# A change to a kernel

A Trainium2 kernel in raw Bass. Each change is traced through the code before it is run; then its result is given, and at the end why.

## The inputs

From the reference program:

~~~python
kernel_name = 'mk_flamingo_gated_d1_seqx_r2_4460f4'
~~~

The reference program's inputs, by name, type and shape:

~~~text
x: float32 [4, 1024, 512]
ctx_1024: float32 [4, 1024, 512]
g_xattn: float32 [1]
g_ffn: float32 [1]
L0_ffn_w_gate: float32 [1536, 512]
L0_ffn_w_up: float32 [1536, 512]
L0_ffn_w_down: float32 [512, 1536]
~~~

## The kernel

This version passes the check below. Parts that the changes do not touch are left out, as marked.

~~~python
from contextlib import ExitStack
import concourse.bass as bass
import numpy as np
from concourse import mybir
ALU = mybir.AluOpType
ACT = mybir.ActivationFunctionType
AX = mybir.AxisListType
F32 = mybir.dt.float32
F32R = mybir.dt.float32r
F16 = mybir.dt.float16
I16 = mybir.dt.int16
U16 = mybir.dt.uint16
RMAX = bass.bass_isa.ReduceOp.max
B, T, H, NH, HD, I = 4, 1024, 512, 16, 32, 1536
N = B * T
NT = N // 128
OT = I // 128
CC = H // 128
NCH = N // 512
MAGIC = 12582912.0
QMAX = 32767.0
SCALE = float(np.float32(1.0) / np.sqrt(np.float32(HD)))
# ... lines 23 to 70 stand in the diff
        self.hf, self.s = hf, s = g // 8, g % 8
        self.p, self.qc = p, qc = hf // 2, hf % 2
        w = 8 * qc + s
        self.inside = 0 <= hf < NHALF
        m = g + 8 + LEAD
        self.hm, self.im = m // 8, m % 8
        self.maxima = 0 <= self.hm < NHALF
        self.out = hf - 1 if s == 3 and 1 <= hf <= NHALF else None
        self.turn = None
        if w == 8 and 0 <= p and p + 2 < NQ:
            self.turn = (p + 2, 0)
        elif w == 0 and 0 <= p and p + 1 < NQ:
# ... lines 83 to 89 stand in the diff
            k = (0, 2, 6, 8, 10, 14).index(w)
            self.rope = (p + 2, k // 3, k % 3)
        elif -10 <= g <= -5:
            self.rope = (1, (g + 10) // 3, (g + 10) % 3)
        self.add = hf - 1 if s == 4 and 1 <= hf < NHALF else None
        self.norm = []
        if w >= 8 and 2 <= p + 3 < NQ:
# ... lines 97 to 114 left out
        if w >= 13 and 0 <= p < NQ:
            self.stats = (p, 0, w - 13)
        elif 5 <= w < 8 and 1 <= p <= NQ:
            self.stats = (p - 1, 1, w - 5)
        self.ln2 = []
# ... lines 120 to 134 stand in the diff
                if i + 1 + j < len(steps):
# ... lines 136 to 141 stand in the diff
        if st.maxima:
            uses += [("max", st.hm, 2 * st.im), ("max", st.hm, 2 * st.im + 1)]
        if st.out is not None:
            uses.append(("out", st.out))
        if st.turn is not None:
            uses.append(("turn", *st.turn))
        uses += [j for j in st.side if j[0] == "wturn"]
# ... lines 149 to 159 left out
def w_no(m, k):
    return 12 * m + k + 1
class Arena:
    def __init__(self, nc):
        self.nc, self.at, self.end = nc, (nc.sbuf_base + 63) // 64 * 64, nc.sbuf_usable_end // 64 * 64
# ... lines 165 to 170 left out
class Kernel:
    def __init__(self, nc, ctx, x, ctx_in, gx, gf, wg, wu, wd, cos_d, sin_d, id_d, bias_d, out):
# ... lines 173 to 183 left out
        self.wt_d = [[nc.dram_tensor(f"wt{m}{j}_scratch", (128, OT, H), F16).ap() for j in range(2)] for m in range(3)]
        self.quad = quad = [ctx.enter_context(nc.psum_tensor(f"quad{i}", [128, 1024], F32)) for i in range(4)]
        self.score = [quad[2][:, 0:512], quad[2][:, 512:1024]]
        self.num, self.den = quad[3][:, 0:512], quad[3][:, 512:1024]
        A = Arena(nc)
        self.ident = A("ident", [128, 128], F32)
# ... lines 190 to 202 left out
        self.wmx = A("wmx", [128, 12], F32)
# ... lines 204 to 212 left out
        self.QA = [A(f"QA{i}", [128, 2 * T], F32R) for i in range(4)]
        self.KA = [A(f"KA{i}", [128, 2 * T], F32R) for i in range(4)]
        self.Pb = [A(f"P{i}", [128, 4, 512], F32) for i in range(NP)]
        self.Ps = [A(f"Ps{i}", [128, 4, 512], F32) for i in range(2)]
# ... lines 217 to 225 stand in the diff
        self.rmn = A("rmn", [128, 8, 4], F32)
        self.ya = [A(f"ya{i}", [128, 8], F32) for i in range(4)]
        self.wsc = A("wsc", [128, 12 * 16], F32)
        self.wrc = A("wrc", [128, 12 * 16], F32)
# ... lines 230 to 236 stand in the diff
        self.xn = A("xn", [128, 8, 128], F32)
        self.t1 = [A(f"t1{i}", [128, 8, 128], F32) for i in range(2)]
        self.t2 = A("t2", [128, 8, 128], F32)
        self.hi = [A(f"hi{i}", [128, T], F32R) for i in range(2)]
        self.lo = [A(f"lo{i}", [128, T], F32R) for i in range(2)]
        gq_at = A.end - 2 * OT * N
        self.gq = nc.alloc_sbuf_tensor_at("gq", [128, OT, N], I16, offset=gq_at)
        A.at = early
        self.Wg = [A(f"Wg{i}", [128, OT, H], F16) for i in range(2)]
        self.xf = [A(f"xf{i}", [128, H], F32) for i in range(NXF)]
        A.at = start
# ... lines 248 to 259 left out
        A.at = gt_at
        self.Wd = [A(f"Wd{i}", [128, OT, H], F16) for i in range(2)]
        assert A.at <= gq_at
        A.at = start
        self.uf = [A(f"uf{i}", [128, GW], F32) for i in range(NUF)]
        self.uq = [A(f"uq{i}", [128, GW], I16) for i in range(NUQ)]
        self.oh = [A(f"oh{i}", [128, OT, 512], F16) for i in range(2)]
        self.ol = [A(f"ol{i}", [128, OT, 512], F16) for i in range(2)]
# ... lines 268 to 273 stand in the diff
            return ctx.enter_context(nc.semaphore(name))
        self.d_id, self.d_g, self.d_cs, self.d_bias = sem("d_id"), sem("d_g"), sem("d_cs"), sem("d_bias")
        self.d_cg = [sem(f"d_cg{i}") for i in range(3)]
        self.d_xg = [sem(f"d_xg{i}") for i in range(4)]
        self.d_xl = [sem(f"d_xl{i}") for i in range(NXL)]
        self.d_st = [sem(f"d_st{i}") for i in range(8)]
        self.d_crow = [sem(f"d_crow{i}") for i in range(2)]
        self.d_x2s = sem("d_x2s")
        self.d_wl = [sem(f"d_wl{i}") for i in range(NWL)]
        self.d_wh = [[sem(f"d_wh{i}{j}") for j in range(2)] for i in range(2)]
# ... lines 284 to 293 left out
        self.pe_tden, self.pe_tnum, self.pe_wturn = sem("pe_tden"), sem("pe_tnum"), sem("pe_wturn")
# ... lines 295 to 297 left out
        self.a_num, self.a_den, self.a_wh = sem("a_num"), sem("a_den"), sem("a_wh")
# ... lines 299 to 302 left out
        self.v_rope0, self.v_lo, self.v_max, self.v_cm, self.v_row = sem("v_rope0"), sem("v_lo"), sem("v_max"), sem("v_cm"), sem("v_row")
        self.v_rec, self.v_x2, self.v_x2b = sem("v_rec"), sem("v_x2"), sem("v_x2b")
        self.v_sum, self.v_st2, self.v_mv2, self.v_r2 = sem("v_sum"), sem("v_st2"), sem("v_mv2"), sem("v_r2")
        self.v_wmax, self.v_wsc, self.v_wmul, self.v_wrnd = sem("v_wmax"), sem("v_wsc"), sem("v_wmul"), sem("v_wrnd")
        self.v_wl, self.v_xc, self.v_xq, self.v_xlo = sem("v_wl"), sem("v_xc"), sem("v_xq"), sem("v_xlo")
        self.v_mx, self.v_sgq, self.v_gab, self.v_gmax = sem("v_mx"), sem("v_sgq"), sem("v_gab"), sem("v_gmax")
        self.v_g2, self.v_q, self.v_pab, self.v_pmax = sem("v_g2"), sem("v_q"), sem("v_pab"), sem("v_pmax")
# ... lines 310 to 313 left out
        self.g_wq, self.g_wall, self.g_red = sem("g_wq"), sem("g_wall"), sem("g_red")
    def bank(self, use, half):
        return self.quad[UNIT[use] % 2][:, 512 * half:512 * half + 512]
    def bank_release(self, use, half):
        n = UNIT[use] - 2
        while n >= 0:
# ... lines 320 to 324 left out
            if kind == "turn":
                return self.v_lo, turn_no(*a, half)
            if half == 0:
# ... lines 328 to 333 stand in the diff
        return self.w_in[2][128 * (k // 3):128 * (k // 3) + 128, 512 * (k % 3):512 * (k % 3) + 512]
# ... lines 335 to 338 left out
QS = {n: k for k, n in enumerate(
    ("sx", "rx", "fg", "fu", "gv", "sg", "gr", "rg", "f2", "g2v", "s2", "g2r", "r2",
# ... lines 341 to 349 left out
    for step in range(1, 49):
# ... lines 351 to 365 left out
def sync_program(e, K):
# ... lines 367 to 380 left out
    def stack(p, h):
# ... lines 382 to 398 left out
        for i in range(2):
            b = 16 * i + 4 * (p % 4) + h
# ... lines 401 to 421 stand in the diff
                dst, src = K.wt_d[m][i][:, n, :], K.wh[n % 2][i][:, :]
            else:
                ct, pc = n // 3, n % 3
                dst = K.wt_d[m][i][:, 4 * pc:4 * pc + 4, 128 * ct:128 * ct + 128]
                src = K.wh[n % 2][i][:, :].rearrange("p (a n) -> p a n", a=4)
            if i == 0:
                e.wait_ge(K.a_wh, w_no(m, n))
            else:
                e.wait_ge(K.v_wl, w_no(m, n))
            e.dma_start(dst, src).then_inc(K.d_wh[n % 2][i], 16)
# ... lines 432 to 456 left out
    for st in STEPS:
# ... lines 458 to 473 left out
        if st.ffn_loads:
            for h in range(2):
                for i in range(2):
                    e.wait_ge(K.d_wh[h][i], 16 * 6)
# ... lines 478 to 483 left out
        for job in st.side:
            if job[0] == "load":
# ... lines 486 to 493 stand in the diff
        k = (12 * cp + ot) if dst_d is K.gate_d else 48 + 4 * ot + cp
        e.wait_ge(K.a_ev, k + 1)
        e.dma_start(dst_d[ot, :, 1024 * cp:1024 * cp + 1024], K.ev[k % NEV][:, :]).then_inc(K.d_ev[k % NEV], 16)
    def load_wu(ot):
        if ot == 0:
            e.wait_ge(K.pe_prj, 36)
# ... lines 500 to 506 stand in the diff
            e.dma_start(K.Wu[ot % 2][i][:, 0, :], K.wt_d[1][i][:, ot, :]).then_inc(K.d_Wu[ot % 2], 16)
    for n in range(NXF):
# ... lines 509 to 514 stand in the diff
            if cp < 3 and ot < 8:
                load_x(8 * cp + 8 + ot)
    def load_gate(n):
        cp, ot = n % 4, n // 4
        k = 12 * cp + ot
# ... lines 520 to 522 left out
        e.dma_start(K.gt[n % NGT][:, :], K.gate_d[ot, :, GW * cp:GW * cp + GW]).then_inc(K.d_gt[n % NGT], 16)
    load_gate(0)
    load_gate(1)
    for ot in range(OT):
        if ot + 1 < OT:
            load_wu(ot + 1)
        for cp in range(4):
            store_projection((ot, cp), K.up_d)
            for n in GATE_PLAN[4 * ot + cp]:
                if n + 2 < 48:
# ... lines 533 to 538 stand in the diff
        n = uf_uses[0]
# ... lines 540 to 549 left out
        ch, ot = TODO[n]
# ... lines 551 to 586 left out
def tensor_program(e, K):
    ident = K.ident[:, :]
    def turn(p, w):
        use = ("turn", p, w)
        for half in range(2):
# ... lines 592 to 598 left out
            for i in range(4):
                mm = e.transpose(K.bank(use, half)[:, 128 * i:128 * i + 128], K.t1[w][:, 4 * half + i, :], ident)
            mm.then_inc(K.pe_turn, 1)
    def row_max(hm, u):
        p, qc, h, qt = hm // 2, hm % 2, u // 4, u % 4
# ... lines 604 to 606 left out
        use = ("max", hm, u)
        if qc == 0 and u % 4 == 0:
            e.wait_ge(K.d_st[2 * k + a], 128 * (p // 2) + 128)
        for c in range(2):
            if c == 0 or K.bank_release(use, 1) != K.bank_release(use, 0):
                e.wait_ge(*K.bank_release(use, c))
            mm = e.matmul(K.bank(use, c), K.QA[k][0:98, q0:q0 + 128], K.KA[k][0:98, a * T + 512 * c:a * T + 512 * c + 512],
                          start=True, stop=True)
        mm.then_inc(K.pe_max, 1)
    def score(hf, kt, h):
        p, qc, j, a = hf // 2, hf % 2, h // 2, h % 2
        k = 2 * (p % 2) + j
        n = score_no(hf, kt, h)
# ... lines 620 to 628 stand in the diff
    e.wait_ge(K.a_aux, 4)
    e.wait_ge(K.v_aux, 4)
    before = None
    for st in STEPS:
# ... lines 633 to 641 left out
        if before is not None and before.inside:
# ... lines 643 to 646 left out
            for h in range(4):
                mm = e.matmul(K.num[32 * h:32 * h + 32, :], K.cg[p % 3][:, kt, 32 * h:32 * h + 32],
                              K.Pb[before.g % NP][:, h, :], start=kt == 0, stop=kt == 7)
            mm.then_inc(K.pe_pv, 1)
        if st.out is not None:
            hf = st.out
            for half, src, sem, done in ((0, K.denT, K.a_den, K.pe_tden), (1, K.numT, K.a_num, K.pe_tnum)):
                ps = K.bank(("out", hf), half)
                e.wait_ge(*K.bank_release(("out", hf), half))
                e.wait_ge(sem, hf + 1)
                for i in range(4):
                    mm = e.transpose(ps[:, 128 * i:128 * i + 128], src[:, 128 * i:128 * i + 128], ident)
                mm.then_inc(done, 1)
        if st.turn is not None:
# ... lines 661 to 673 stand in the diff
                e.wait_ge(K.a_den, hf)
# ... lines 675 to 678 left out
            for h in range(4):
                mm = e.matmul(K.den[32 * h:32 * h + 32, :], K.ones[:, :], K.Ps[n % 2][:, h, :], start=n == 0, stop=n == 3)
# ... lines 681 to 693 stand in the diff
        mm.then_inc(K.pe_tx, 1)
    def project(k, W, wslot, cp, nq, between):
        z = k % nq
        for h in range(2):
            c0 = 1024 * cp + 512 * h
# ... lines 699 to 703 left out
            if k < 48:
                e.wait_ge(K.v_xlo, c0 // 128 + 4)
            terms = [(W[0], K.x_hi, c) for c in range(CC)] + [(W[0], K.x_lo, c) for c in range(CC)] + [(W[1], K.x_hi, c) for c in range(CC)]
            for n, (w_, x_, c) in enumerate(terms):
                mm = e.matmul(K.quad[z][:, 512 * h:512 * h + 512], w_[:, wslot, 128 * c:128 * c + 128], x_[:, c, c0:c0 + 512],
                              start=n == 0, stop=n == 11)
        mm.then_inc(K.pe_prj, 1)
    for n in range(4):
        turn_x(n)
    e.wait_ge(K.d_Wg, 32)
# ... lines 714 to 721 stand in the diff
            project(48 + 4 * ot + cp, K.Wu[ot % 2], 0, cp, 4, ())
    for ch in range(NCH):
        k = ch % 2
        for i in range(4):
            n = 4 * ch + i
            z = n % 8
            ps = K.quad[z // 2][:, 512 * (z % 2):512 * (z % 2) + 512]
# ... lines 729 to 735 left out
            for ot in range(OT):
                if i == 0:
                    e.wait_ge(K.v_ol, OT * ch + ot + 1)
                for o, r in ((K.oh, 0), (K.ol, 0), (K.oh, 1)):
                    mm = e.matmul(ps, o[k][:, ot, sl], K.Wd[r][:, ot, :], start=m == 0, stop=m == 3 * OT - 1)
                    m += 1
            mm.then_inc(K.pe_down, 1)
def scalar_program(e, K):
# ... lines 744 to 761 left out
    def exponent(hf, kt, h):
# ... lines 763 to 765 left out
        if h == 0 and n >= NP:
            m = n - NP
            e.wait_ge(K.pe_pv, m + 1)
            if m // 2 < 4 * (NHALF - 1):
                e.wait_ge(K.g_sum, m // 2 + 1)
# ... lines 771 to 776 stand in the diff
    for i in range(4):
        e.activation(K.QA[i][96:128, :], K.half[96:128, 0:1].to_broadcast([32, 2 * T]), ACT.Copy, scale=0.0, bias=1.0).then_inc(K.a_aux, 1)
    e.wait_ge(K.d_bias, 16)
    e.activation(K.biasr[:, :], K.Pb[NP - 1][0:32, 0:2, :].rearrange("p a n -> p (a n)"), ACT.Copy).then_inc(K.a_bias, 1)
# ... lines 781 to 784 left out
    for st in STEPS:
# ... lines 786 to 793 left out
        if st.den_out is not None:
# ... lines 795 to 798 left out
            e.activation(K.denT[:, :], K.den, ACT.Copy).then_inc(K.a_den, 1)
# ... lines 800 to 802 left out
        if st.turn is not None:
            turned(*st.turn, 0)
# ... lines 805 to 820 stand in the diff
        if k >= NEV:
            e.wait_ge(K.v_mx, k - NEV + 1)
            e.wait_ge(K.d_ev[k % NEV], 16 * (k // NEV))
        e.activation(K.ev[k % NEV][:, :], K.quad[k % nq][:, :], ACT.Copy).then_inc(K.a_ev, 1)
    e.wait_ge(K.d_x2s, 16 * NQ)
    for n in range(4):
        high_x(n)
    for cp in range(4):
        for ot in range(OT):
            if cp == ot == 0:
# ... lines 831 to 838 stand in the diff
    def sigmoid(n, i):
# ... lines 840 to 843 left out
        e.activation(K.sgm[n % NSG][:, :], view(n), ACT.Sigmoid, scale=sg).then_inc(K.a_sig, 1)
    e.wait_ge(K.v_q, Q_NO["g_r"])
    for ot in range(OT):
        for cp in range(4):
# ... lines 848 to 860 left out
    first, beside = g2_tail()
# ... lines 862 to 887 left out
        ch, ot = TODO[n]
# ... lines 889 to 897 left out
def vector_program(e, K):
    def row_stats(m):
        e.wait_ge(K.d_xl[m % NXL], 16 * (m // NXL) + 16)
        e.bn_stats(K.st1[m % 2][:, :], K.xl[m % NXL][:, :]).then_inc(K.v_st1, 1)
        e.wait_ge(K.v_st1, m + 1)
        e.bn_aggr(K.mv1[:, m, :], K.st1[m % 2][:, :]).then_inc(K.v_mv1, 1)
# ... lines 904 to 916 left out
    def layer_norm(job):
        what, n = job
        if what == "stat":
            row_stats(n)
        elif what == "r0":
            deviation_0(K.nwt, K.mv1, n, K.v_mv1, 8 * n + 8, K.v_r1, 6 * n)
        elif what == "r1":
            deviation_1(K.nwt, n, K.g_pow1, K.v_r1, 6 * n)
        elif what == "r2":
            deviation_2(K.nwt, K.rs1, n, K.v_r1, 6 * n)
            e.wait_ge(K.v_r1, 6 * n + 5)
            c = slice(8 * n, 8 * n + 8)
            e.scalar_tensor_tensor(K.nm1[:, c], K.mv1[:, c, 0], -1.0, K.rs1[:, c], ALU.mult, ALU.mult).then_inc(K.v_r1, 1)
    def row_max(hm, u):
        cm = K.cm[hm % 2]
        e.wait_ge(K.pe_max, max_no(hm, u))
        if u == 0:
# ... lines 934 to 946 stand in the diff
        if p > 0 and w == 0 and half == 0:
            for h in range(4):
                e.wait_ge(K.d_st[4 * ((p - 1) % 2) + h], 128 * ((p - 1) // 2) + 128)
        e.tensor_tensor(K.lo[w][:, c], K.bank(("turn", p, w), half), K.hi[w][:, c], ALU.subtract).then_inc(K.v_lo, 1)
    def centre_x(n):
# ... lines 952 to 954 left out
        e.tensor_scalar(K.xf[n % NXF][:, :], K.xf[n % NXF][:, :], K.mv2[:, n, 0:1], K.rs2[:, n:n + 1], ALU.subtract, ALU.mult).then_inc(K.v_xc, 1)
    for i in range(4):
# ... lines 957 to 965 stand in the diff
    cb = K.cos[:, :, :].unsqueeze(2).to_broadcast([128, 8, 4, HD])
    sb = K.sin[:, :, :].unsqueeze(2).to_broadcast([128, 8, 4, HD])
    e.wait_ge(K.d_cs, 32)
    e.wait_ge(K.a_xn, 8)
    e.tensor_tensor(o1, v, cb, ALU.mult).then_inc(K.v_rope0, 1)
    e.wait_ge(K.g_rope, 1)
    e.tensor_tensor(o2[:, :, :, 0:16], v[:, :, :, 16:32], sb[:, :, :, 0:16], ALU.mult).then_inc(K.v_rope0, 1)
    e.tensor_tensor(o2[:, :, :, 16:32], v[:, :, :, 0:16], sb[:, :, :, 16:32], ALU.mult).then_inc(K.v_rope0, 1)
    e.wait_ge(K.v_rope0, 3)
    e.tensor_tensor(K.t1[0][:, :, :], K.t1[0][:, :, :], K.t2[:, :, :], ALU.add).then_inc(K.v_rope0, 1)
# ... lines 976 to 978 left out
    def weight_now(job):
        what, m = job[:2]
# ... lines 981 to 991 stand in the diff
            e.tensor_scalar(K.wsc[:, :], K.wsc[:, :], 1.0 / 7.0, 1e-12, ALU.mult, ALU.max).then_inc(K.v_wsc, 1)
            e.wait_ge(K.v_wsc, 6 * m + 1)
            e.reciprocal(K.wrc[:, :], K.wsc[:, :]).then_inc(K.v_wsc, 1)
            e.tensor_reduce(wm[:, 4 * m:4 * m + 1], K.wsc[:, :], AX.X, ALU.max).then_inc(K.v_wsc, 1)
        elif what == "wnorm":
            e.wait_ge(K.g_wall, m + 1)
            e.tensor_scalar(wm[:, 4 * m + 2:4 * m + 3], wm[:, 4 * m + 1:4 * m + 2], 1.0 / 256.0, None, ALU.mult).then_inc(K.v_wsc, 1)
            e.wait_ge(K.v_wsc, 6 * m + 4)
# ... lines 1000 to 1022 stand in the diff
        base = 9 * b
        if stage == "a":
            e.wait_ge(K.v_st2, stats_no(4 * b + 3))
            e.tensor_reduce(ya[0][:, :], K.rmx[:, :, :], AX.X, ALU.max).then_inc(K.v_mv2, 1)
            e.tensor_reduce(ya[1][:, :], K.rmn[:, :, :], AX.X, ALU.min).then_inc(K.v_mv2, 1)
# ... lines 1028 to 1043 left out
    for st in STEPS:
# ... lines 1045 to 1047 left out
        if st.out is not None:
            hf = st.out
            p, qc = hf // 2, hf % 2
# ... lines 1051 to 1061 left out
            e.tensor_tensor(y.rearrange("p i (h d) -> p i h d", d=HD), num, K.rdn[:, :, :].unsqueeze(3).to_broadcast([128, 4, 4, HD]),
                            ALU.mult).then_inc(K.v_x2, 1)
            if hf == NHALF - 1:
                e.wait_ge(K.v_x2, hf + 1)
                e.tensor_tensor(y, y, K.xg[p % 4][:, 4 * qc:4 * qc + 4, :], ALU.add).then_inc(K.v_x2b, 1)
        if st.turn is not None:
# ... lines 1068 to 1075 stand in the diff
            layer_norm_2(b, stage)
        if st.ffn_loads:
            for n in range(NXF):
                centre_x(n)
# ... lines 1080 to 1085 stand in the diff
            n = st.sum[1]
            e.wait_ge(K.a_exp, score_no(st.hf, st.s, 3))
            e.wait_ge(K.pe_den, 4 * st.hf + n - 1)
            e.tensor_tensor(K.Ps[n % 2][:, :, :], K.Pb[(st.g - 1) % NP][:, :, :], K.Pb[st.g % NP][:, :, :], ALU.add).then_inc(K.v_sum, 1)
        if st.stats is not None:
            p, qc, part = st.stats
# ... lines 1092 to 1104 left out
    sc = {n: K.scalar(k) for n, k in QS.items()}
# ... lines 1106 to 1111 left out
    def quant_scale(b, f, names, ops):
        v, s, r0, r = (sc[n] for n in names)
        e.tensor_scalar(v, b, f, 1.0 / QMAX, ALU.mult, ALU.mult).then_inc(K.v_q, 1)
        e.wait_ge(K.v_q, Q_NO[ops[0]])
        e.tensor_scalar(s, v, 1e-12, None, ALU.max).then_inc(K.v_q, 1)
        e.wait_ge(K.v_q, Q_NO[ops[1]])
        e.reciprocal(r0, s).then_inc(K.v_q, 1)
        e.wait_ge(K.v_q, Q_NO[ops[2]])
        e.tensor_tensor(r, r0, f, ALU.mult).then_inc(K.v_q, 1)
    e.wait_ge(K.v_r2, 9 * B)
    b0 = global_max(K.ymax[:, :], "x_row")
    e.tensor_scalar(sc["sx"], b0, 1.0 / QMAX, 1e-12, ALU.mult, ALU.max).then_inc(K.v_q, 1)
# ... lines 1124 to 1137 stand in the diff
    def largest(k, col):
        e.wait_ge(K.a_ev, k + 1)
        e.tensor_reduce(K.mxt[:, col:col + 1], K.ev[k % NEV][:, :], AX.X, ALU.max, apply_absolute_value=True).then_inc(K.v_mx, 1)
# ... lines 1141 to 1150 left out
    for cp in range(4):
        for ot in range(OT):
# ... lines 1153 to 1155 left out
            largest(12 * cp + ot, 4 * ot + cp)
            if cp < 3:
                n = 8 * cp + 8 + ot
                if 1 <= ot < 9:
                    centre_x(n - 1)
# ... lines 1161 to 1166 stand in the diff
    quant_scale(bg, sc["fg"], ("gv", "sg", "gr", "rg"), ("g_v", "g_s", "g_r0"))
    e.tensor_scalar(sc["f2"], sc["sg"], 1.0 / 65536.0, None, ALU.mult).then_inc(K.v_q, 1)
    def view(n):
        return K.gq[:, n // 4, GW * (n % 4):GW * (n % 4) + GW]
    def round_sigmoid(n, i):
        e.wait_ge(K.a_sig, i + 1)
        e.tensor_scalar(K.sgq[n % NSG][:, :], K.sgm[n % NSG][:, :], 65536.0, 65535.0, ALU.mult, ALU.min).then_inc(K.v_sgq, 1)
# ... lines 1174 to 1176 left out
        e.scalar_tensor_tensor(view(n), K.sgq[n % NSG][:, :], sc["r2"], view(n), ALU.mult, ALU.mult).then_inc(K.v_g2, 1)
    for ot in range(OT):
        for cp in range(4):
# ... lines 1180 to 1203 left out
    first, beside = g2_tail()
# ... lines 1205 to 1230 left out
        ch, ot = TODO[n]
# ... lines 1232 to 1237 left out
        ch, ot = TODO[n]
# ... lines 1239 to 1248 left out
    for ch in range(NCH):
        for i in range(4):
# ... lines 1251 to 1255 left out
            ps = K.quad[z // 2][:, 512 * (z % 2):512 * (z % 2) + 512]
# ... lines 1257 to 1260 left out
def gpsimd_program(e, K):
    cb = K.cos[:, :, :].unsqueeze(2).to_broadcast([128, 8, 4, HD])
    sb = K.sin[:, :, :].unsqueeze(2).to_broadcast([128, 8, 4, HD])
    def rope(p, w, part):
        src = K.cg[p % 3] if w else K.xn
# ... lines 1266 to 1278 left out
        elif part == 1:
# ... lines 1280 to 1284 left out
            mm = e.tensor_tensor(o2[:, :, :, 16:32], v[:, :, :, 0:16], sb[:, :, :, 16:32], ALU.mult)
# ... lines 1286 to 1289 left out
        else:
# ... lines 1291 to 1294 left out
            e.tensor_tensor(K.t1[w][:, :, :], K.t1[w][:, :, :], K.t2[:, :, :], ALU.add).then_inc(K.g_rope, 1)
# ... lines 1296 to 1299 left out
    def power(nw, sem, count, out):
        if count == 1 and out is K.g_pow1:
# ... lines 1302 to 1307 stand in the diff
            rope(*st.rope)
        if st.add is not None:
            hf = st.add
            p, qc = hf // 2, hf % 2
            y = K.x2s[:, 4 * qc:4 * qc + 4, :]
            e.wait_ge(K.v_x2, hf + 1)
            e.tensor_tensor(y, y, K.xg[p % 4][:, 4 * qc:4 * qc + 4, :], ALU.add).then_inc(K.g_x2, 1)
        for b, stage in st.ln2:
            if stage == "r0":
                power(K.nwu, K.v_r2, 9 * b + 1, K.g_pow2)
# ... lines 1318 to 1337 stand in the diff
            e.wait_ge(K.a_exp, score_no(hf, st.s, 3))
            if k >= 2:
                e.wait_ge(K.pe_den, k - 1)
# ... lines 1341 to 1346 stand in the diff
    with ExitStack() as ctx:
        K = Kernel(nc, ctx, x, ctx_in, gx, gf, wg, wu, wd, cos_d, sin_d, id_d, bias_d, out)
        block = ctx.enter_context(nc.Block())
        @block.sync
        def _(e):
            sync_program(e, K)
        @block.tensor
        def _(e):
            tensor_program(e, K)
        @block.vector
        def _(e):
            vector_program(e, K)
        @block.scalar
        def _(e):
            scalar_program(e, K)
        @block.gpsimd
        def _(e):
            gpsimd_program(e, K)
_INS = ['x', 'ctx_1024', 'g_xattn', 'g_ffn', 'L0_ffn_w_gate', 'L0_ffn_w_up', 'L0_ffn_w_down']
def constants():
# ... lines 1367 to 1373 left out
    row = slope.astype(np.float32).astype(np.float64)[:, None] * (np.arange(T) - (T - 1))[None, :] / SCALE
# ... lines 1375 to 1379 left out
def kernel(**inputs):
# ... lines 1381 to 1387 left out
    for name, a in {**given, **constants()}.items():
        arrays[f"in_{name}_dram"] = a
        args.append(nc.dram_tensor(f"in_{name}_dram", a.shape, _mybir.dt.from_np(a.dtype), kind="ExternalInput").ap())
    args.append(nc.dram_tensor("out_0_dram", (B, T, H), _mybir.dt.float32, kind="ExternalOutput").ap())
# ... lines 1392 to 1394 left out
~~~

## The check

Each version is built for the chip and then run in the instruction-level simulator with its race detector on. The run must end, and the outputs must be finite and agree with the reference within bounds. A version can fail by a data race, a semaphore race, a deadlock, NaN or inf, wrong values, a read of memory that it has not written, or a refusal by the build. The simulator fills memory that was never written with NaN and refuses most reads of bytes that still belong to an earlier tile.

## Change 1, to the kernel above

~~~diff
--- before.py
+++ after.py
@@ -23,48 +23,56 @@
 NQ = B * NH // 4
 NHALF = 2 * NQ
 LEAD = 3
-NXL, NWL, NWQ, NP = 4, 3, 2, 4
+NXL, NWL, NWQ, NP = 4, 4, 2, 4
 NXF, NEV, GW = 4, 3, 1024
 NGT, NSG = 3, 2
 NUF, NUQ, NXR = 4, 3, 3
 LATE = 14
-def layer_norm_steps(first, last):
-    steps = []
-    for n in range(8 * first, 8 * last + 3):
-        step = []
-        if n < 8 * last:
-            step.append(("load", n))
-        if n >= 8 * first + 3:
-            m = n - 3
-            step.append(("stat", m))
-            if m % 8 == 7:
-                step.append(("r0", m // 8))
-        steps.append(step)
-        if step[-1][0] == "r0":
-            b = step[-1][1]
-            steps += [[], [("r1", b)], [("r2", b)]]
-    return steps
-def weight_steps(m):
-    steps, step = [], []
-    for k in range(14):
-        if k < 12:
-            step.append(("wload", m, k))
-        if k >= 2:
-            step.append(("wmax", m, k - 2))
-        if m < 2 or k % 2 == 1:
-            steps.append(step)
-            step = []
-    steps += [[("wscale", m)], [("wall", m), ("wload", m, 12)], [("wload", m, 13)]]
-    for k in range(14):
-        step = [("wnorm", m)] if k == 0 else []
-        if k + 2 < 12:
-            step.append(("wload", m, 14 + k))
-        if k >= 2:
-            step.append(("wturn", m, k - 2))
-        if k < 12:
-            step.append(("wround", m, k))
-        steps.append(step)
-    return steps
+def layer_norm_jobs():
+    jobs = {}
+    for n in range(8, NT):
+        g = n - 8
+        jobs.setdefault(g, []).append(("load", n))
+        jobs.setdefault(g + 2, []).append(("stat", n))
+        if n % 8 == 7:
+            for j, what in enumerate(("r0", "r1", "r2")):
+                jobs.setdefault(g + 3 + j, []).append((what, n // 8))
+    return jobs
+def gate_weight_jobs():
+    jobs = {}
+    def put(g, *job):
+        jobs.setdefault(g, []).append(job)
+    for k in range(OT):
+        put(32 + 2 * k, "wload", 0, k)
+        put(34 + 2 * k, "wmax", 0, k)
+    put(58, "wscale", 0)
+    put(59, "wall", 0)
+    put(61, "wnorm", 0)
+    for k in range(OT):
+        put(64 + 4 * k, "wload", 0, 12 + k)
+        put(67 + 4 * k, "wround", 0, k)
+        put(68 + 4 * k, "wscaled", 0, k)
+        put(70 + 4 * k, "wturn", 0, k)
+        put(72 + 4 * k, "wstore", 0, k)
+    return jobs
+def other_weight_jobs():
+    jobs = {}
+    def put(u, *job):
+        jobs.setdefault(u, []).append(job)
+    for m, u in ((1, 0), (2, 22)):
+        for k in range(OT):
+            put(u + k // 2, "wload", m, k)
+            put(u + k // 2 + 1, "wmax", m, k)
+        put(u + 7, "wscale", m)
+        put(u + 7, "wall", m)
+        put(u + 8, "wnorm", m)
+        for k in range(OT):
+            put(u + 7 + k, "wload", m, 12 + k)
+            put(u + 9 + k, "wround", m, k)
+            put(u + 9 + k, "wscaled", m, k)
+            put(u + 10 + k, "wturn", m, k)
+            put(u + 11 + k, "wstore", m, k)
+    return jobs
 class Step:
     def __init__(self, g):
         self.g = g
@@ -83,7 +91,6 @@
             self.turn = (p + 1, 1)
         elif g == -3:
             self.turn = (1, 0)
-        self.free_for_side = hf >= 0 and self.out is None and self.turn is None
         self.side = []
         self.rope = None
         if 0 <= p and p + 2 < NQ and w in (0, 2, 6, 8, 10, 14):
@@ -120,15 +127,9 @@
         self.ffn_loads = (hf, s) == (NHALF - 1, 6)
 def all_steps():
     steps = [Step(g) for g in range(-8 - LEAD, 8 * NHALF + 8)]
-    jobs = layer_norm_steps(1, B)
-    for m in range(3):
-        jobs += weight_steps(m)
-    k = 0
-    for st in steps:
-        if st.free_for_side and k < len(jobs):
-            st.side = jobs[k]
-            k += 1
-    assert k == len(jobs)
+    for jobs in (layer_norm_jobs(), gate_weight_jobs()):
+        for st in steps:
+            st.side += jobs.get(st.g, [])
     for i, st in enumerate(steps):
         if 8 * st.qc + st.s == 8 and 1 <= st.p <= NQ and st.p % 4 == 0:
             for j, stage in enumerate(("a", "r0", None, "r1", "r2")):
@@ -136,6 +137,19 @@
                     steps[i + 1 + j].ln2.append((st.p // 4 - 1, stage))
     return steps
 STEPS = all_steps()
+TILE_JOBS = other_weight_jobs()
+def x_tile(u):
+    cp, ot = u // OT, u % OT
+    return 8 * cp + 8 + ot - 2 if cp < 3 and 2 <= ot < 10 else None
+def turned_beside_gate():
+    found = [("x", n) for n in range(8)]
+    for u in range(48):
+        if x_tile(u) is not None:
+            found.append(("x", x_tile(u)))
+        found += [j for j in TILE_JOBS.get(u, []) if j[0] == "wturn"]
+    return found
+BESIDE = turned_beside_gate()
+BESIDE_NO = {job: n for n, job in enumerate(BESIDE)}
 def unit_uses():
     uses = [("turn", 0, 1), ("turn", 0, 0)]
     for st in STEPS:
@@ -217,9 +231,10 @@
         self.numT = A("numT", [128, 512], F32)
         self.denT = A("denT", [128, 512], F32)
         self.rdn = A("rdn", [128, 4, 4], F32)
+        x2s_at = A.at
         self.x2s = A("x2s", [128, 8, 128], F32)
         self.cm = [A(f"cm{i}", [128, 32], F32) for i in range(2)]
-        self.crow = [A(f"crow{i}", [128, 32], F32) for i in range(2)]
+        self.crow = [A(f"crow{i}", [32, 128], F32) for i in range(2)]
         self.st1 = [A(f"st1{i}", [128, 6], F32) for i in range(2)]
         self.st2 = A("st2", [128, 8, 4, 6], F32)
         self.rmx = A("rmx", [128, 8, 4], F32)
@@ -230,7 +245,7 @@
         x_and_w = A.at
         self.xl = [A(f"xl{i}", [128, H], F32) for i in range(NXL)]
         A.at = x_and_w
-        self.wl = [A(f"wl{i}", [128, 512], F32) for i in range(NWL)]
+        self.wl = [A(f"wl{i}", [128, 512], F32) for i in range(3)]
         self.wq = [A(f"wq{i}", [128, 512], F32) for i in range(NWQ)]
         self.wh = [[A(f"wh{i}{j}", [128, 512], F16) for j in range(2)] for i in range(2)]
         early = A.at
@@ -268,6 +283,8 @@
         self.oq = [A(f"oq{i}", [128, 512], I16) for i in range(2)]
         self.xr2 = [A(f"xr2{i}", [128, H], F32) for i in range(NXR)]
         assert A.at <= gt_at
+        A.at = x2s_at
+        self.wl.append(A("wl3", [128, 512], F32))
         self.prt = [self.ol[0][:, 4 * i:4 * i + 4, :].rearrange("p a n -> p (a n)").bitcast(F32) for i in range(2)]
         self.pab = [self.ol[1][:, 2 * i:2 * i + 2, :].rearrange("p a n -> p (a n)").bitcast(I16) for i in range(2)]
         def sem(name):
@@ -328,6 +345,20 @@
                 return self.v_wl, w_no(*a)
             n -= 2
         return None
+    def beside_bank(self, job):
+        z = BESIDE_NO[job] % 2
+        return self.quad[3][:, 512 * z:512 * z + 512]
+    def beside_release(self, job):
+        n = BESIDE_NO[job] - 2
+        if n < 0:
+            return None
+        return (self.v_xlo, BESIDE[n][1] + 1) if BESIDE[n][0] == "x" else (self.v_wl, w_no(*BESIDE[n][1:]))
+    def w_buffer(self, m, k):
+        if m == 0:
+            return k % 3, k // 3, (0, k - 3) if k >= 3 else None
+        n = 24 * (m - 1) + k
+        old = ((n - 4) // 24 + 1, (n - 4) % 24) if n >= 4 else (0, 21 + n) if n < 3 else None
+        return n % 4, n // 4 + (8 if n % 4 < 3 else 0), old
     def w_tile(self, m, k):
         if m < 2:
             return self.w_in[m][128 * k:128 * k + 128, :]
@@ -401,21 +432,23 @@
             e.dma_start(K.KA[k][96 + i:97 + i, c].bitcast(F32), K.biasr[b:b + 1, :].bitcast(F32)).then_inc(sem, 16)
     def write_rows(hf):
         p, qc, k = hf // 2, hf % 2, hf % 2
-        e.wait_ge(K.v_row, hf + 1)
+        e.wait_ge(K.v_row, 4 * hf + 4)
         for j in range(2):
-            row = K.QA[2 * (p % 2) + j][98:99, T * qc:T * qc + T].bitcast(F32).rearrange("o (n i q) -> o i n q", n=8, q=32)
-            for i in range(4):
-                e.dma_start(row[:, i], K.crow[k][32 * i + 8 * j:32 * i + 8 * j + 8, :]).then_inc(K.d_crow[k], 16)
+            row = K.QA[2 * (p % 2) + j][98:99, T * qc:T * qc + T].bitcast(F32).rearrange("o (n q) -> o n q", q=128)
+            e.dma_start(row, K.crow[k][8 * j:8 * j + 8, :]).then_inc(K.d_crow[k], 16)
     def load_weight(m, k):
-        n = 24 * m + k
-        m0, k0 = (n - NWL) // 24, (n - NWL) % 24
-        if n < NWL:
+        z, use, old = K.w_buffer(m, k)
+        if (m, k) == (0, 0):
             e.wait_ge(K.v_st1, NT)
-        elif k0 < 12:
-            e.wait_ge(K.v_wmax, w_no(m0, k0))
-        else:
-            e.wait_ge(K.g_wq, w_no(m0, k0 - 12))
-        e.dma_start(K.wl[n % NWL][:, :], K.w_tile(m, k % 12)).then_inc(K.d_wl[n % NWL], 16)
+        if (m, k) == (1, 3):
+            e.wait_ge(K.v_st2, 12 * NQ)
+        if old is not None:
+            m0, k0 = old
+            if k0 < 12:
+                e.wait_ge(K.v_wmax, w_no(m0, k0))
+            else:
+                e.wait_ge(K.g_wq, w_no(m0, k0 - 12))
+        e.dma_start(K.wl[z][:, :], K.w_tile(m, k % 12)).then_inc(K.d_wl[z], 16)
     def store_weight(m, n):
         for i in range(2):
             if m < 2:
@@ -486,8 +519,7 @@
                 load_rows(job[1])
             if job[0] == "wload":
                 load_weight(*job[1:])
-        for job in st.side:
-            if job[0] == "wturn":
+            if job[0] == "wstore":
                 store_weight(*job[1:])
     def store_projection(n, dst_d):
         ot, cp = n
@@ -500,7 +532,7 @@
             e.wait_ge(K.a_xhi, NT)
             for h in range(2):
                 for i in range(2):
-                    e.wait_ge(K.d_wh[h][i], 16 * 18)
+                    e.wait_ge(K.d_wh[h][i], 16 * 12)
         if ot >= 2:
             e.wait_ge(K.pe_prj, 48 + 4 * (ot - 2) + 4)
         for i in range(2):
@@ -509,6 +541,11 @@
         load_x(n + NXF)
     for cp in range(4):
         for ot in range(OT):
+            for job in TILE_JOBS.get(12 * cp + ot, []):
+                if job[0] == "wload":
+                    load_weight(*job[1:])
+                if job[0] == "wstore":
+                    store_weight(*job[1:])
             if (cp, ot) == (3, 6):
                 load_wu(0)
             store_projection((ot, cp), K.gate_d)
@@ -533,6 +570,9 @@
                     load_gate(n + 2)
             if 4 * ot + cp + 1 == 32:
                 e.wait_ge(K.a_gq, 48)
+                for h in range(2):
+                    for i in range(2):
+                        e.wait_ge(K.d_wh[h][i], 16 * 18)
                 e.dma_start(K.Wd[0][:, :, :], K.wt_d[2][0]).then_inc(K.d_Wd, 16)
     uf_uses = [0]
     def load_up(ot, sl, w):
@@ -620,9 +660,14 @@
         if n > 2:
             e.wait_ge(K.a_exp, n - 2)
         if kt == 0 and h == 0:
-            e.wait_ge(K.d_crow[hf % 2], 128 * (hf // 2) + 128)
+            e.wait_ge(K.d_crow[hf % 2], 32 * (hf // 2) + 32)
         e.matmul(K.score[a], K.KA[k][0:99, a * T + 128 * kt:a * T + 128 * kt + 128],
                  K.QA[k][0:99, T * qc + 512 * a:T * qc + 512 * a + 512], start=True, stop=True).then_inc(K.pe_score, 1)
+    def turn_weight(m, n, ps):
+        e.wait_ge(K.g_wq, w_no(m, n))
+        for i in range(4):
+            mm = e.transpose(ps[:, 128 * i:128 * i + 128], K.wq[n % NWQ][:, 128 * i:128 * i + 128], ident)
+        mm.then_inc(K.pe_wturn, 1)
     e.wait_ge(K.d_id, 16)
     for w in (1, 0):
         turn(0, w)
@@ -661,13 +706,8 @@
             turn(*st.turn)
         for job in st.side:
             if job[0] == "wturn":
-                m, n = job[1:]
-                ps = K.bank(job, 0)
                 e.wait_ge(*K.bank_release(job, 0))
-                e.wait_ge(K.g_wq, w_no(m, n))
-                for i in range(4):
-                    mm = e.transpose(ps[:, 128 * i:128 * i + 128], K.wq[n % NWQ][:, 128 * i:128 * i + 128], ident)
-                mm.then_inc(K.pe_wturn, 1)
+                turn_weight(*job[1:], K.bank(job, 0))
         if st.dens is not None:
             hf, n = st.dens
             if n == 0 and hf > 0:
@@ -681,13 +721,12 @@
             mm.then_inc(K.pe_den, 1)
         before = st
     def turn_x(n):
-        z = n % 2
-        ps = K.quad[3][:, 512 * z:512 * z + 512]
+        ps = K.beside_bank(("x", n))
         if n < 2:
             e.wait_ge(K.a_den, NHALF)
             e.wait_ge(K.a_num, NHALF)
         else:
-            e.wait_ge(K.v_xlo, n - 1)
+            e.wait_ge(*K.beside_release(("x", n)))
         e.wait_ge(K.v_xq, n + 1)
         for a in range(4):
             mm = e.transpose(ps[:, 128 * a:128 * a + 128], K.xf[n % NXF][:, 128 * a:128 * a + 128], ident)
@@ -714,8 +753,13 @@
     for cp in range(4):
         for ot in range(OT):
             project(12 * cp + ot, K.Wg, ot, cp, 3, range(4, 8) if cp == ot == 0 else ())
-            if cp < 3 and 2 <= ot < 10:
-                turn_x(8 * cp + 8 + ot - 2)
+            if x_tile(12 * cp + ot) is not None:
+                turn_x(x_tile(12 * cp + ot))
+            for job in TILE_JOBS.get(12 * cp + ot, []):
+                if job[0] == "wturn":
+                    e.wait_ge(*K.beside_release(job))
+                    turn_weight(*job[1:], K.beside_bank(job))
+    e.wait_ge(K.v_wl, 36)
     for ot in range(OT):
         e.wait_ge(K.d_Wu[ot % 2], 32 * (ot // 2) + 32)
         for cp in range(4):
@@ -771,6 +815,11 @@
             else:
                 e.wait_ge(K.v_sum, m // 2 - 4 * (NHALF - 1) + 1)
         e.activation(K.Pb[pb][:, h, :], K.score[h % 2], ACT.Exp, scale=SCALE).then_inc(K.a_exp, 1)
+    def high_weight(m, n, ps):
+        e.wait_ge(K.pe_wturn, w_no(m, n))
+        if 6 * m + n // 2 > 0:
+            e.wait_ge(K.d_wh[n % 2][0], 16 * (6 * m + n // 2))
+        e.activation(K.wh[n % 2][0][:, :], ps, ACT.Copy).then_inc(K.a_wh, 1)
     e.wait_ge(K.d_g, 32)
     e.activation(K.tg[:, :], K.gg[:, :], ACT.Tanh).then_inc(K.a_tg, 1)
     e.wait_ge(K.g_half, 1)
@@ -805,16 +854,12 @@
             turned(*st.turn, 1)
         for job in st.side:
             if job[0] == "wturn":
-                m, n = job[1:]
-                e.wait_ge(K.pe_wturn, w_no(m, n))
-                if 6 * m + n // 2 > 0:
-                    e.wait_ge(K.d_wh[n % 2][0], 16 * (6 * m + n // 2))
-                e.activation(K.wh[n % 2][0][:, :], K.bank(job, 0), ACT.Copy).then_inc(K.a_wh, 1)
+                high_weight(*job[1:], K.bank(job, 0))
         for p, i in st.norm:
             normalize(p, i, i + 1)
     def high_x(n):
         e.wait_ge(K.pe_tx, n + 1)
-        src = K.quad[3][:, 512 * (n % 2):512 * (n % 2) + 512].rearrange("p (a n) -> p a n", a=4)
+        src = K.beside_bank(("x", n)).rearrange("p (a n) -> p a n", a=4)
         e.activation(K.x_hi[:, :, 128 * n:128 * n + 128], src, ACT.Copy, bias=-MAGIC).then_inc(K.a_xhi, 1)
     def evict(k, nq):
         e.wait_ge(K.pe_prj, k + 1)
@@ -831,8 +876,11 @@
                 for n in range(4, 8):
                     high_x(n)
             evict(12 * cp + ot, 3)
-            if cp < 3 and 2 <= ot < 10:
-                high_x(8 * cp + 8 + ot - 2)
+            if x_tile(12 * cp + ot) is not None:
+                high_x(x_tile(12 * cp + ot))
+            for job in TILE_JOBS.get(12 * cp + ot, []):
+                if job[0] == "wturn":
+                    high_weight(*job[1:], K.beside_bank(job))
     sg, rg, ru = K.scalar(QS["sg"]), K.scalar(QS["rg"]), K.scalar(QS["ru"])
     def view(n):
         return K.gq[:, n // 4, GW * (n % 4):GW * (n % 4) + GW]
@@ -934,13 +982,14 @@
             if hm < 2:
                 e.wait_ge(K.v_cm, hm + 1)
             else:
-                e.wait_ge(K.v_row, hm - 1)
+                e.wait_ge(K.v_row, 4 * hm - 4)
         e.tensor_reduce(cm[:, u:u + 1], K.quad[UNIT["max", hm, u] % 2][:, :], AX.X, ALU.max).then_inc(K.v_max, 1)
     def turn_rows(hm):
         e.wait_ge(K.v_max, max_no(hm, 15))
         if hm >= 2:
-            e.wait_ge(K.d_crow[hm % 2], 128 * (hm // 2))
-        e.transpose(K.crow[hm % 2][:, :], K.cm[hm % 2][:, :]).then_inc(K.v_row, 1)
+            e.wait_ge(K.d_crow[hm % 2], 32 * (hm // 2))
+        for i in range(4):
+            e.transpose(K.crow[hm % 2][:, 32 * i:32 * i + 32], K.cm[hm % 2][32 * i:32 * i + 32, :]).then_inc(K.v_row, 1)
     def low_part(p, w, half):
         c = slice(512 * half, 512 * half + 512)
         e.wait_ge(K.a_hi, turn_no(p, w, half))
@@ -957,9 +1006,10 @@
         e.memset(K.KA[i][96:128, :].bitcast(F32), -1.0).then_inc(K.v_aux, 1)
     for i in range(2):
         e.memset(K.cm[i][:, :], 0.0).then_inc(K.v_cm, 1)
-    for step in layer_norm_steps(0, 1):
-        for job in step:
-            layer_norm(job)
+    for n in range(8):
+        row_stats(n)
+    for what in ("r0", "r1", "r2"):
+        layer_norm((what, 0))
     v = K.xn[:, :, :].rearrange("p i (h d) -> p i h d", d=HD)
     o1 = K.t1[0][:, :, :].rearrange("p i (h d) -> p i h d", d=HD)
     o2 = K.t2[:, :, :].rearrange("p i (h d) -> p i h d", d=HD)
@@ -981,11 +1031,11 @@
         wm = K.wmx
         if what == "wmax":
             k = job[2]
-            n = 24 * m + k
-            e.wait_ge(K.d_wl[n % NWL], 16 * (n // NWL) + 16)
+            z, use, _ = K.w_buffer(m, k)
+            e.wait_ge(K.d_wl[z], 16 * use + 16)
             if k == 0 and m > 0:
                 e.wait_ge(K.g_wq, 12 * m)
-            e.tensor_reduce(K.wsc[:, 16 * k:16 * k + 16], K.wl[n % NWL][:, :].rearrange("p (b e) -> p b e", e=32), AX.X, ALU.max,
+            e.tensor_reduce(K.wsc[:, 16 * k:16 * k + 16], K.wl[z][:, :].rearrange("p (b e) -> p b e", e=32), AX.X, ALU.max,
                             apply_absolute_value=True).then_inc(K.v_wmax, 1)
         elif what == "wscale":
             e.wait_ge(K.v_wmax, 12 * m + 12)
@@ -1000,23 +1050,20 @@
             e.reciprocal(wm[:, 4 * m + 3:4 * m + 4], wm[:, 4 * m + 2:4 * m + 3]).then_inc(K.v_wsc, 1)
             e.wait_ge(K.v_wsc, 6 * m + 5)
             e.tensor_scalar(K.wsc[:, :], K.wsc[:, :], wm[:, 4 * m + 3:4 * m + 4], None, ALU.mult).then_inc(K.v_wsc, 1)
-    def weight_late(job):
-        what, m, k = job
-        if what == "wturn":
-            h = k % 2
-            e.wait_ge(K.a_wh, w_no(m, k))
-            if 6 * m + k // 2 > 0:
-                e.wait_ge(K.d_wh[h][1], 16 * (6 * m + k // 2))
-            e.tensor_tensor(K.wh[h][1][:, :], K.bank(job, 0), K.wh[h][0][:, :], ALU.subtract).then_inc(K.v_wl, 1)
-        elif what == "wround":
-            n = 24 * m + 12 + k
-            j = n % NWL
-            blk = K.wl[j][:, :].rearrange("p (b e) -> p b e", e=32)
-            rb = K.wrc[:, 16 * k:16 * k + 16].unsqueeze(2).to_broadcast([128, 16, 32])
-            e.wait_ge(K.d_wl[j], 16 * (n // NWL) + 16)
-            e.tensor_tensor(blk, blk, rb, ALU.mult).then_inc(K.v_wmul, 1)
-            e.wait_ge(K.v_wmul, w_no(m, k))
-            e.tensor_scalar(K.wl[j][:, :], K.wl[j][:, :], MAGIC, MAGIC, ALU.add, ALU.subtract).then_inc(K.v_wrnd, 1)
+    def low_weight(m, k, ps):
+        h = k % 2
+        e.wait_ge(K.a_wh, w_no(m, k))
+        if 6 * m + k // 2 > 0:
+            e.wait_ge(K.d_wh[h][1], 16 * (6 * m + k // 2))
+        e.tensor_tensor(K.wh[h][1][:, :], ps, K.wh[h][0][:, :], ALU.subtract).then_inc(K.v_wl, 1)
+    def round_weight(m, k):
+        z, use, _ = K.w_buffer(m, 12 + k)
+        blk = K.wl[z][:, :].rearrange("p (b e) -> p b e", e=32)
+        rb = K.wrc[:, 16 * k:16 * k + 16].unsqueeze(2).to_broadcast([128, 16, 32])
+        e.wait_ge(K.d_wl[z], 16 * use + 16)
+        e.tensor_tensor(blk, blk, rb, ALU.mult).then_inc(K.v_wmul, 1)
+        e.wait_ge(K.v_wmul, w_no(m, k))
+        e.tensor_scalar(K.wl[z][:, :], K.wl[z][:, :], MAGIC, MAGIC, ALU.add, ALU.subtract).then_inc(K.v_wrnd, 1)
     def layer_norm_2(b, stage):
         s = slice(8 * b, 8 * b + 8)
         ya = K.ya
@@ -1068,8 +1115,8 @@
             low_part(*st.turn, 0)
             low_part(*st.turn, 1)
         for job in st.side:
-            if job[0] in ("wturn", "wround"):
-                weight_late(job)
+            if job[0] == "wturn":
+                low_weight(*job[1:], K.bank(job, 0))
         if st.rows is not None:
             turn_rows(st.rows)
         for b, stage in st.ln2:
@@ -1080,6 +1127,8 @@
         for job in st.side:
             if job[0] in ("stat", "r0", "r1", "r2"):
                 layer_norm(job)
+            elif job[0] == "wround":
+                round_weight(*job[1:])
             else:
                 weight_now(job)
         if st.sum is not None and st.hf == NHALF - 1:
@@ -1124,14 +1173,13 @@
     e.wait_ge(K.v_q, Q_NO["x_s"])
     e.reciprocal(sc["rx"], sc["sx"]).then_inc(K.v_q, 1)
     e.tensor_tensor(sc["fg"], sc["sx"], K.wmx[:, 2:3], ALU.mult).then_inc(K.v_q, 1)
-    e.tensor_tensor(sc["fu"], sc["sx"], K.wmx[:, 6:7], ALU.mult).then_inc(K.v_q, 1)
     def quant_x(n):
         if n == 0:
             e.wait_ge(K.v_q, Q_NO["x_r"])
         e.wait_ge(K.v_xc, n + 1)
         e.tensor_scalar(K.xf[n % NXF][:, :], K.xf[n % NXF][:, :], sc["rx"], MAGIC, ALU.mult, ALU.add).then_inc(K.v_xq, 1)
     def low_x(n):
-        src = K.quad[3][:, 512 * (n % 2):512 * (n % 2) + 512].rearrange("p (a n) -> p a n", a=4)
+        src = K.beside_bank(("x", n)).rearrange("p (a n) -> p a n", a=4)
         c = slice(128 * n, 128 * n + 128)
         e.wait_ge(K.a_xhi, n + 1)
         e.scalar_tensor_tensor(K.x_lo[:, :, c], src, MAGIC, K.x_hi[:, :, c], ALU.subtract, ALU.subtract).then_inc(K.v_xlo, 1)
@@ -1161,6 +1209,15 @@
                     quant_x(n - 1)
                 if 2 <= ot < 10:
                     low_x(n - 2)
+            for job in TILE_JOBS.get(12 * cp + ot, []):
+                if job[0] == "wturn":
+                    low_weight(*job[1:], K.beside_bank(job))
+                elif job[0] == "wround":
+                    round_weight(*job[1:])
+                else:
+                    weight_now(job)
+    e.wait_ge(K.v_wsc, 12)
+    e.tensor_tensor(sc["fu"], sc["sx"], K.wmx[:, 6:7], ALU.mult).then_inc(K.v_q, 1)
     e.wait_ge(K.v_mx, 48)
     bg = global_max(K.mxt[:, :], "g_row")
     e.wait_ge(K.v_q, Q_NO["fu"])
@@ -1302,6 +1359,21 @@
             e.wait_ge(K.g_half, 1)
         e.wait_ge(sem, count)
         e.tensor_tensor(nw[1][:, :], nw[0][:, :], K.half[:, :], ALU.pow).then_inc(out, 1)
+    def weight(job):
+        if job[0] == "wall":
+            m = job[1]
+            e.wait_ge(K.v_wsc, 6 * m + 3)
+            e.partition_all_reduce(K.wmx[:, 4 * m + 1:4 * m + 2], K.wmx[:, 4 * m:4 * m + 1], 128, RMAX).then_inc(K.g_wall, 1)
+        elif job[0] == "wscaled":
+            m, k = job[1:]
+            blk = K.wl[K.w_buffer(m, 12 + k)[0]][:, :].rearrange("p (b e) -> p b e", e=32)
+            scale = K.wsc[:, 16 * k:16 * k + 16].unsqueeze(2).to_broadcast([128, 16, 32])
+            e.wait_ge(K.v_wrnd, w_no(m, k))
+            if k == 0:
+                e.wait_ge(K.v_wsc, 6 * m + 6)
+            if w_no(m, k) > NWQ:
+                e.wait_ge(K.pe_wturn, w_no(m, k) - NWQ)
+            e.tensor_tensor(K.wq[k % NWQ][:, :].rearrange("p (b e) -> p b e", e=32), blk, scale, ALU.mult).then_inc(K.g_wq, 1)
     power(K.nwt, K.v_r1, 1, K.g_pow1)
     for st in STEPS:
         if st.rope is not None:
@@ -1318,20 +1390,8 @@
         for job in st.side:
             if job[0] == "r0":
                 power(K.nwt, K.v_r1, 6 * job[1] + 1, K.g_pow1)
-            elif job[0] == "wall":
-                m = job[1]
-                e.wait_ge(K.v_wsc, 6 * m + 3)
-                e.partition_all_reduce(K.wmx[:, 4 * m + 1:4 * m + 2], K.wmx[:, 4 * m:4 * m + 1], 128, RMAX).then_inc(K.g_wall, 1)
-            elif job[0] == "wround":
-                m, k = job[1:]
-                blk = K.wl[(24 * m + 12 + k) % NWL][:, :].rearrange("p (b e) -> p b e", e=32)
-                scale = K.wsc[:, 16 * k:16 * k + 16].unsqueeze(2).to_broadcast([128, 16, 32])
-                e.wait_ge(K.v_wrnd, w_no(m, k))
-                if k == 0:
-                    e.wait_ge(K.v_wsc, 6 * m + 6)
-                if w_no(m, k) > NWQ:
-                    e.wait_ge(K.pe_wturn, w_no(m, k) - NWQ)
-                e.tensor_tensor(K.wq[k % NWQ][:, :].rearrange("p (b e) -> p b e", e=32), blk, scale, ALU.mult).then_inc(K.g_wq, 1)
+            else:
+                weight(job)
         if st.sum is not None and st.hf < NHALF - 1:
             hf, n = st.sum
             k = 4 * hf + n
@@ -1341,6 +1401,10 @@
             e.tensor_tensor(K.Ps[n % 2][:, :, :], K.Pb[(st.g - 1) % NP][:, :, :], K.Pb[st.g % NP][:, :, :], ALU.add).then_inc(K.g_sum, 1)
     power(K.nwu, K.v_r2, 9 * (B - 1) + 1, K.g_pow2)
     for n, name in enumerate(("x_row", "g_row", "h_row", "u_row", "o_row")):
+        if n == 1:
+            for u in range(48):
+                for job in TILE_JOBS.get(u, []):
+                    weight(job)
         e.wait_ge(K.v_q, Q_NO[name])
         e.partition_all_reduce(K.red[2 * n + 1][:, :], K.red[2 * n][:, :], 128, RMAX).then_inc(K.g_red, 1)
 def flamingo_block_kernel(nc, x, ctx_in, gx, gf, wg, wu, wd, cos_d, sin_d, id_d, bias_d, out):
~~~

### Trace

**Step 1, hunks in order.**
- NWL 3→4. Job builders are replaced. m=0 weights stay in STEPS at fixed g. m=1 and m=2 move beside the 48 gate tiles (`TILE_JOBS`).
- `x_tile`, `BESIDE` and `BESIDE_NO` number the uses of the two quad[3] banks.
- `crow` becomes [32,128]. `wl` has three buffers, with `wl3` laid over `x2s`.
- `w_buffer` gives slot, use count and previous owner. `load_weight`, `round_weight` and the wmax job use it.
- `write_rows`, `turn_rows`, `row_max` and `score` get new v_row and d_crow counts.
- Sync: wstore jobs are separate. The d_wh wait in `load_wu(0)` falls from 16*18 to 16*12, and 16*18 appears before the Wd[0] load.
- Tensor, scalar and vector: weight helpers are called in both phases, and tensor adds `wait_ge(K.v_wl, 36)`.
- Vector: "fu" moves after the gate loop. GpSimd: the tile jobs run after the "x_row" reduce.

**Step 2, crow.** Four transposes write `crow[:, 32*i:32*i+32]` from `cm[32*i:32*i+32, :]`, so crow[u, 32i+q] = cm[32i+q, u]. The Trainium skill on VectorE says its transpose works in 32×32 blocks, and each call is one such block with a single input. The row view is "(n q)" with q=128, giving index 128n+32i+q, which equals the old (n i q) index. v_row rises 4 per hf: `write_rows` waits 4hf+4, and `row_max` waits 4hm-4 = 4(hm-2)+4. Two DMAs give 32 per use: hf=0 waits 32, hf=31 waits 32*15+32 = 512, and `turn_rows(2)` waits 32. The counts agree.

**Step 3, weight slots.** m=0: k=0..23, z=k%3, use k//3 from 0 to 7. For m≥1, n=0 gives z=0, use 8, old (0,21), and 21%3=0. n=3 gives z=3, use 0, no owner. n=4 gives z=0, use 9, old (1,0). n=24 gives z=0, use 14, old (1,20), so it waits g_wq w_no(1,8). n=47 gives z=3, use 11. Each d_wl threshold is 16*use+16. Slot reuse is covered.

**Step 4, wl3 over x2s.** Are x2s readers finished? (1,3) loads at u=1. Before that, sync ran `store_projection` for u=0, waiting a_ev 1. That evict follows scalar's `e.wait_ge(K.d_x2s, 16 * NQ)`, so every x2s store has landed. The bn_stats side is `e.wait_ge(K.v_st2, 12 * NQ)`; the per-quad count is in left-out lines. wl3 takes 2048 of 4096 bytes. No earlier x2s access remains open on the printed lines.

**Step 5, m=0 in STEPS.** Loads of x rows run g=0..23, stats to g=25, and r0 for batch 1 at g=10. wload starts at g=32 behind `v_st1 >= NT`, so xl, which shares those bytes, is done. wturn falls at g=70+4k, hence s=6 or 2; out is at s=3 and the printed turns from g=0 on are at s=0, so the banks follow the order of `unit_uses`. k=11: wturn 114, wstore 116, below 264. wround (67+4k) precedes wscaled (68+4k), which precedes wturn (70+4k). No cycle appears.

**Step 6, tile jobs, deadlock.** m=1: wload at u=0..5 and 7..18, wmax 1..6, wscale and wall 7, wnorm 8, wround 9..20, wturn 10..21, wstore 11..22. m=2 is shifted by 22, so its last wturn is at 43 and last wstore at 44. At u=10 tensor waits g_wq 13. GpSimd's wscaled waits v_wrnd 13 from vector at u=9, whose `largest(9)` needs the evict of projection 9, already issued by tensor. Sync's (1,16) at u=11 waits g_wq 13, produced for u=9. high_weight(1,2) at u=12 waits store (1,0), issued at u=11. v_wsc grows 6 per matrix; wnorm waits g_wall 2, and wall waits v_wsc 9. "fu" waits 12 and keeps its place in the v_q order. All waits point to earlier work.

**Step 7, quad[3].** Order in all three engines is x then wturn per tile. At u=14 the list gives x 16 and then (1,4); each waits for the v_xlo or v_wl of the entry two before. Gate projections use quads 0..2 only, and up projections start after v_wl 36. The banks hold.

**Step 8, the lowered d_wh wait.** Question: what else did 16*18 in `load_wu(0)` protect? Each d_wh[h][i] gets six stores per matrix, 18 in all. For wt_d[1], 12 suffices, and the wt_d[2][0] read is covered by the new 16*18. But `gq` shares SBUF: gq_at is A.end − 2*12*4096 = A.end − 98304 and gq runs to A.end. The skill's SBUF page gives 224 KiB per partition, so gq_at ≤ 229376−98304 = 131072. Before wh stand QA and KA (65536), Pb (32768), Ps (16384), together 114688. Adding ident 512, numT and denT 4096, x2s 4096, wsc and wrc 1536, wl 6144 and wq 4096 gives 135168, hidden buffers not counted. wh therefore starts above gq_at, and since Wg and xf come after `early`, wh ends before A.end. All four wh buffers lie inside gq.

**Step 9, who orders the last wh reads.** wstore (2,10) issues at u=43 and (2,11) at u=44, four DMAs reading wh. The last high_weight and low_weight calls wait at most 16*17, so together they cover (2,8) and (2,9). Afterwards the only printed wait on `d_wh` for the eighteenth store is in sync, at `4 * ot + cp + 1 == 32`, following `e.wait_ge(K.a_gq, 48)`. So it comes after every gq fill. Before, sync waited 16*18 at u=42's `load_wu(0)`, earlier than `load_gate(0)`, whose d_gt semaphore carried the order on to gq's writer. Now sync reaches load_gate having waited only 16*12.

Could d_ev carry it? evict(48) waits the store of k=45, issued after wstore (2,11) on the same queue. The skill's DMA page says completion is not FIFO per issuing engine, so it is doubtful whether that proves anything about the wh reads. v_wl 36 counts vector's write of wh, not the DMA's read. The gq writer's lines (848–860) are left out, but they are unchanged, and the old placement explains why they needed no d_wh wait. The fill of gq around ot 5–7 and the two last wstores are likely unordered.

**Step 10, remaining places.** wl, wq and wl3 are last read by GpSimd and tensor; scalar's wait on pe_wturn 36 covers both before gq. Whether left-out code still names `layer_norm_steps` cannot be seen. The 768 bytes of crow growth cannot be totalled.

**Step 11, weighing.** Values should be right, since real time between u=44 and those gq tiles is long. Ordering is what is likely missing: DMA reads of wh for (2,10) and (2,11) against writes of gq over the same bytes. The forecast is a data race there. The doubt is whether an unseen line or the detector's treatment of DMAs on one queue supplies an order.

Verdict before the run: it fails with a data race (chance of passing: 40 in 100).

### Result

The version passed the check. It also gave the right result on a Trainium2 chip.

## Why change 1 passed

A near version read memory that it had not written, or went out of bounds:

~~~text
RuntimeError: Attempt to read data for sbuf tensor wmx_78 (id: 35) accessed memory that's uninitialized
~~~

From that version to this one:

~~~diff
--- before.py
+++ after.py
@@ -1174,5 +1174,4 @@
     e.reciprocal(sc["rx"], sc["sx"]).then_inc(K.v_q, 1)
     e.tensor_tensor(sc["fg"], sc["sx"], K.wmx[:, 2:3], ALU.mult).then_inc(K.v_q, 1)
-    e.tensor_tensor(sc["fu"], sc["sx"], K.wmx[:, 6:7], ALU.mult).then_inc(K.v_q, 1)
     def quant_x(n):
         if n == 0:
@@ -1218,4 +1217,6 @@
                 else:
                     weight_now(job)
+    e.wait_ge(K.v_wsc, 12)
+    e.tensor_tensor(sc["fu"], sc["sx"], K.wmx[:, 6:7], ALU.mult).then_inc(K.v_q, 1)
     e.wait_ge(K.v_mx, 48)
     bg = global_max(K.mxt[:, :], "g_row")
~~~

The place most easily broken is the first read of `K.wmx[:, 6:7]`. Column 6 is `4*m+2` for m=1, and only the "wnorm" job writes it. That job used to run in `STEPS`, before the scale section. `other_weight_jobs` now puts it at `put(u + 8, "wnorm", m)`, so for m=1 at gate tile 8, inside vector's 48-tile loop.

The near version still formed `sc["fu"]` just after `sc["fg"]`, ahead of that loop. On vector's own in-order stream the read preceded the write, and the simulator stopped on `wmx_78`, uninitialized. The message names the tensor, not the instruction; the differing lines, which only move this read and put a wait before it, tie it to this read.

The passing version issues "fu" after the loop, behind `e.wait_ge(K.v_wsc, 12)`. Each matrix adds six to v_wsc: three in "wscale", three in "wnorm". Matrix 1 writes column 6 on increment 10, so 12 covers it. Column 2, for "fg", belongs to matrix 0, still in `STEPS`. "fu" still precedes the g maximum, so the v_q numbering holds.

The deciding rule, that memory is written before it is read, comes from the check and the message. A wait alone at the old place would have hung, since the write comes later on the same queue (not run).

The trace in hindsight. Step 6 passed over the deciding place with "'fu' waits 12 and keeps its place in the v_q order". It looked only for deadlock and never asked who writes `K.wmx[:, 6:7]` or whether the old position would precede tile 8. The "wnorm" line with `4 * m + 2` and `put(u + 8, "wnorm", m)` answer both.

Steps 8 and 9 produced the wrong forecast. Step 8's overlap sum recounts to 135168, and no printed line makes the gq writer wait on `d_wh` for the eighteenth wh store. Step 9 then called the fill and the last wstores unordered with lines 848 to 860 unseen, and its "around ot 5–7" rests on no printed count. Step 11 did name an unseen line or the detector's treatment of one queue as a doubt, but the verdict still went against the version. The run reported no race. Perhaps the detector orders DMAs of one queue, so that a gate load issued after the wstores carries the order through d_gt, or perhaps a left-out line supplies the order; no run shows which. The skill's DMA page does not grant completion order per issuing engine, though the one chip run was right. The passing version contains this pattern.

Step 9's remark that the old placement "explains" the absent wait was inference.

To carry over. When a job that computes a scale moves later in a program, find every reader of the column it writes and check that each comes after it in issue order, not only that its semaphore count is right.
